# A change to a kernel

A Trainium2 kernel in Tile. Each change is traced through the code before it is run; then its result is given, and at the end why.

## The inputs

From the reference program:

~~~python
kernel_name = 'mk_gnn_preln_d2_gnn_r8_21e7b8'
~~~

The reference program's inputs, by name, type and shape:

~~~text
x: float32 [12500, 256]
src: int32 [200000]
dst: int32 [200000]
edge_weight: float32 [200000]
edge_weight1: float32 [200000, 1]
L0_gnn_weight: float32 [256, 256]
L1_gnn_Wq: float32 [256, 256]
L1_gnn_bq: float32 [256]
L1_gnn_Wk: float32 [256, 256]
L1_gnn_bk: float32 [256]
L1_gnn_Wv: float32 [256, 256]
L1_gnn_bv: float32 [256]
L1_gnn_Wo: float32 [256, 256]
L1_gnn_bo: float32 [256]
~~~

## The kernel

This version passes the check below. Parts that the changes do not touch are left out, as marked.

~~~python
import math
from contextlib import ExitStack
import concourse.bass as bass
from concourse import mybir
from concourse.masks import make_identity
F32 = mybir.dt.float32
I32 = mybir.dt.int32
U8 = mybir.dt.uint8
I16 = mybir.dt.int16
ALU = mybir.AluOpType
AF = mybir.ActivationFunctionType
AX = mybir.AxisListType
PSUM = bass.MemoryType.PSUM
DRAM = bass.MemoryType.DRAM
N, E, D, H, DH = 12500, 200000, 256, 8, 32
P = 128
G = 512
W = G // P
NG = (E + G - 1) // G
NBLK = (NG + P - 1) // P
TAIL = E - (NG - 1) * G
NPT = 3
NS = NPT * P
# ... lines 24 to 28 left out
HC = 4
# ... lines 30 to 34 left out
NBT = (NG + NB - 1) // NB
# ... lines 36 to 39 left out
OL, OU = 2, 3
PACE = N ** 0.5 / NG
END = NG + LAG + 6
# ... lines 43 to 45 left out
SW = 125
SCALE = float(DH) ** -0.5
def blk(g):
    return g // P, g % P
class Gnn:
    def __init__(self, tc, ins, out):
        self.tc, self.nc, self.i, self.out = tc, tc.nc, ins, out
    def consts(self, cp):
        nc = self.nc
        self.ident = cp.tile([P, P], F32, name="ident")
        make_identity(nc, self.ident)
        it = cp.tile([P, P], I32, name="it")
        nc.gpsimd.iota(it, pattern=[[1, P]], base=0, channel_multiplier=0)
        self.iof = cp.tile([P, P], F32, name="iof")
        nc.vector.tensor_copy(self.iof, it)
        ic = cp.tile([P, 1], I32, name="ic")
        nc.gpsimd.iota(ic, pattern=[[1, 1]], base=0, channel_multiplier=1)
        self.pcol = cp.tile([P, 1], F32, name="pcol")
        nc.vector.tensor_copy(self.pcol, ic)
        self.npcol = cp.tile([P, 1], F32, name="npcol")
        nc.vector.tensor_scalar(self.npcol, self.pcol, -1.0, None, op0=ALU.mult)
        self.trash = cp.tile([P, 1], F32, name="trash")
        nc.vector.tensor_scalar(self.trash, self.pcol, float(N), None, op0=ALU.add)
        self.lower = cp.tile([P, P], F32, name="lower")
        nc.vector.tensor_scalar(self.lower, self.iof, self.pcol, None, op0=ALU.is_lt)
        nb = NB * H
        self.selg = cp.tile([nb, NB], F32, name="selg")
        self.selh = cp.tile([nb, H], F32, name="selh")
        nc.vector.tensor_reduce(self.selg, self.ident[:nb, :nb].rearrange("p (g h) -> p g h", h=H), op=ALU.add, axis=AX.X)
        nc.vector.tensor_reduce(self.selh, self.ident[:nb, :nb].rearrange("p (g h) -> p h g", h=H), op=ALU.add, axis=AX.X)
        self.sort_consts(it, ic)
        self.eps = cp.tile([P, 1], F32, name="eps")
        nc.vector.memset(self.eps, EPS)
    def sort_consts(self, it, ic):
        nc, kp = self.nc, self.k0
        ev = kp.tile([P, 1], I32, name="ev")
        nc.vector.tensor_scalar(ev, ic, 1, None, op0=ALU.bitwise_and)
        self.sgn = kp.tile([P, 1], F32, name="sgn")
        nc.vector.tensor_scalar(self.sgn, ev, -2.0, 1.0, op0=ALU.mult, op1=ALU.add)
        gr = kp.tile([P, P], I32, name="gr")
        nc.vector.tensor_scalar(gr, it, 1, None, op0=ALU.logical_shift_right)
        nc.vector.tensor_tensor(gr, gr, it, op=ALU.bitwise_xor)
        self.turn = kp.tile([P, 7, P], F32, name="turn")
        for j in range(7):
            bt = kp.tile([P, P], I32, name="bt", bufs=2)
            nc.vector.tensor_scalar(bt, gr, j, 1, op0=ALU.logical_shift_right, op1=ALU.bitwise_and)
            nc.vector.tensor_scalar(self.turn[:, j], bt, -2.0, 1.0, op0=ALU.mult, op1=ALU.add)
        self.iop = self.tp.tile([P, G], F32, name="iop")[:, :P]
        nc.vector.tensor_copy(self.iop, self.iof)
    def load_group_rows(self, t, v, b, pad):
# ... lines 96 to 99 left out
        r = NG - 1 - b * P
# ... lines 101 to 104 left out
        if pad:
            nc.sync.dma_start(t[r:r + 1, TAIL:, None],
                              bass.AP(tensor=v.tensor, offset=v.offset + E - 1, ap=[[1, 1], [0, G - TAIL], [1, 1]]))
    def cols(self, rows, ng, outs):
        nc = self.nc
        pc = self.tp.tile([P, G], F32, name="tps", bufs=2).rearrange("p (w e) -> p w e", e=P)
        for w in range(W):
            nc.tensor.transpose(pc[:, w, :ng], rows[:ng, w * P:(w + 1) * P], self.ident[:ng, :ng])
        for o in outs:
            nc.scalar.copy(o[:, :ng, :].rearrange("p g w -> p w g"), pc[:, :, :ng])
    def prep_a(self, b):
        nc, cp, wp = self.nc, self.kp, self.wp
        ng = min(P, NG - b * P)
        si = wp.tile([P, G], I32, name="si", bufs=1)
        self.load_group_rows(si, self.i["src"], b, True)
        di = wp.tile([P, G], I32, name="di", bufs=1)
        self.load_group_rows(di, self.i["dst"], b, True)
        ei = wp.tile([P, G], F32, name="W")
        self.load_group_rows(ei, self.i["edge_weight"], b, False)
        if b < NPT:
            ki = wp.tile([P, G], I32, name="ki", bufs=1)
            nc.vector.tensor_scalar(ki, si, float(BIAS), None, op0=ALU.add)
            nc.vector.tensor_scalar(ki, ki, 14, None, op0=ALU.logical_shift_left)
            nc.vector.tensor_tensor(ki, ki, di, op=ALU.bitwise_or)
# ... lines 129 to 139 stand in the diff
        for j, c, o in ((4, PACE * (1 + 1e-5), -OL - 1), (5, PACE * (1 - 1e-5), OU)):
            v = gb[:, j:j + 1]
# ... lines 142 to 147 stand in the diff
        self.gb[b], self.gi[b] = gb, gi
        sf = wp.tile([P, G], F32, name="sf", bufs=1)
        nc.vector.tensor_copy(sf, si)
        ci = self.csi[b] = cp.tile([P, P, W], I32, name=f"ci{b}")
        if b < NPT:
            self.cols(sf, ng, [ci])
            return
        sh = wp.tile([P, G], I16, name="sh", bufs=1)
        nc.vector.tensor_copy(sh, si)
        nc.sync.dma_start(self.SR[:ng], sh[:ng])
        l0 = self.l0r = self.k0.tile([P, G], F32, name="l0r")
        nc.vector.tensor_scalar(l0, df, gb[:, 0:1], None, op0=ALU.subtract)
        self.csf, self.cl0, self.cew = [self.k0.tile([P, P, W], F32, name=f"c{k}") for k in range(3)]
        self.cols(sf, ng, [self.csf, ci])
        self.cols(l0, ng, [self.cl0])
        self.cols(ei, ng, [self.cew])
# ... lines 164 to 197 stand in the diff
                nc.tensor.transpose(ps[:, w * P:(w + 1) * P], t[:, w * P:(w + 1) * P], self.ident)
            return ps
        for k in range(1, 10):
            stage(1 << (k - 1), True)
            yield
            for j in range(k - 2, -1, -1):
                stage(1 << j)
                yield
        for k in range(10, 17):
            kt, vt = turned(K), turned(V)
            K = wp.tile([P, G], F32, name="K")
            nc.vector.tensor_tensor(K.rearrange("p (w e) -> p w e", e=P), kt.rearrange("p (w e) -> p w e", e=P),
                                    self.turn[:, k - 10][:, None, :].to_broadcast([P, W, P]), op=ALU.mult)
# ... lines 211 to 217 stand in the diff
            kt, vt = turned(K), turned(V)
            K = wp.tile([P, G], F32, name="K")
            nc.scalar.copy(K, kt)
            V = wp.tile([P, G], F32, name="W")
            nc.scalar.copy(V, vt)
            stage(G // 2, kp=kt, vp=vt)
            yield
            for j in range(7, -1, -1):
                stage(1 << j)
                yield
        k0 = self.k0
        dT = k0.tile([P, G], I32, name=f"dT{b}")
        ki = K.bitcast(I32)
        nc.vector.tensor_scalar(dT, ki, (1 << 14) - 1, None, op0=ALU.bitwise_and)
        sp = wp.tile([P, G], I32, name="sp", bufs=1)
        nc.vector.tensor_scalar(sp, ki, 14, None, op0=ALU.logical_shift_right)
# ... lines 234 to 236 left out
        nc.scalar.copy(eT, V)
        yield
        rows = turned(sf)
        bc = wp.tile([P, 1], F32, name="bc", bufs=1)
        nc.vector.tensor_reduce(bc, rows, op=ALU.min, axis=AX.X)
        nc.vector.memset(bc[0:1], float(BIAS))
        gs = k0.tile([P, 1], I32, name=f"gs{b}")
        nc.vector.tensor_scalar(gs, bc, -float(BIAS), None, op0=ALU.add)
        br = tp.tile([P, G], F32, name="tps", bufs=2)[:, :P]
        nc.tensor.transpose(br, bc.to_broadcast([P, P]), self.ident)
        bs = wp.tile([P, P], F32, name="bs", bufs=1)
        nc.scalar.copy(bs, br)
        sT = k0.tile([P, G], F32, name=f"sT{b}")
        nc.vector.tensor_tensor(sT.rearrange("p (w e) -> p w e", e=P), sf.rearrange("p (w e) -> p w e", e=P),
                                br[:, None, :].to_broadcast([P, W, P]), op=ALU.subtract)
        yield
# ... lines 253 to 259 left out
        nc.vector.tensor_scalar(fm[:, 2:3], bs[:, P - 1:], float(N - P + BIAS), None, op0=ALU.is_lt)
        nc.vector.tensor_scalar(fm[:, 3:4], fm[:, 1:2], float(P - 1), None, op0=ALU.is_gt)
        nc.vector.tensor_scalar(fm[:, 0:1], fm[:, 0:1], float(P), None, op0=ALU.is_gt)
# ... lines 263 to 265 left out
    def layernorm_relu(self, xt, h, r=P):
        mv = self.ln_stats(xt, r)
        sd = self.ln_root(mv, r)
        self.ln_scale(sd, mv, r)
        self.ln_norm(xt, h, sd, r)
    def ln_stats(self, xt, r):
        nc, wp = self.nc, self.wp
        st = wp.tile([P, 6], F32, name="st")
        nc.vector.bn_stats(st[:r], xt[:r])
        mv = wp.tile([P, 2], F32, name="mv", bufs=5)
        nc.vector.bn_aggr(mv[:r], st[:r])
        return mv
    def ln_root(self, mv, r):
        sd = self.wp.tile([P, 2], F32, name="sd", bufs=5)
        self.nc.scalar.activation(sd[:r, 0:1], mv[:r, 1:2], AF.Sqrt, bias=self.eps[:r])
        return sd
    def ln_scale(self, sd, mv, r):
        nc = self.nc
        nc.vector.reciprocal(sd[:r, 0:1], sd[:r, 0:1])
        nc.vector.scalar_tensor_tensor(sd[:r, 1:2], mv[:r, 0:1], -1.0, sd[:r, 0:1], op0=ALU.mult, op1=ALU.mult)
    def ln_norm(self, xt, h, sd, r):
        self.nc.scalar.activation(h[:r], xt[:r], AF.Relu, bias=sd[:r, 1:2], scale=sd[:r, 0:1])
# ... lines 288 to 319 stand in the diff
        cnt = wp.tile([P, W], F32, name="cnt", bufs=1)
        scr = wp.tile([P, P], F32, name="scr", bufs=1)
        for w in range(W):
            nc.vector.tensor_scalar(oh[:, w], self.iop, self.cl0[:, p, w:w + 1], self.cew[:, p, w:w + 1],
                                    op0=ALU.is_equal, op1=ALU.mult)
            nc.vector.scalar_tensor_tensor(scr, S[:, w], 1.0, self.lower, op0=ALU.mult, op1=ALU.mult,
                                           accum_out=cnt[:, w:w + 1])
        tr = wp.tile([P, W], F32, name="tr", bufs=1)
        nc.vector.tensor_scalar(tr, cnt, 0.0, self.trash, op0=ALU.is_gt, op1=ALU.mult)
        idx = wp.tile([P, W], I32, name="idx")
        nc.vector.tensor_tensor(idx, tr, self.csf[:, p], op=ALU.max)
        yield
        pct = self.bank().rearrange("p (w e) -> p w e", e=P)
        for w in range(W):
            nc.tensor.matmul(pct[:, w], oh[:, w], S[:, w], start=True, stop=True)
        ct = wp.tile([P, W, P], F32, name="ct", bufs=1)
        nc.scalar.copy(ct, pct)
        ms = wp.tile([P, W, D], F32, name="ms")
        for a in range(W // 2):
            pm = self.bank().rearrange("p (c d) -> p c d", d=D)
            for c in range(2):
# ... lines 341 to 354 stand in the diff
        def load(c):
            X[c] = wp.tile([P, HC, D], F32, name="xh", bufs=3)
            v, n = rows(self.i["x"], c)
            nc.sync.dma_start(X[c][:, :n], v)
            if N - (c * HC + n) * P < P and n < HC:
# ... lines 360 to 379 stand in the diff
            for k in range(2):
                nc.tensor.transpose(pt[:, k, :r], T[i]["h"][:r, k * P:(k + 1) * P], self.ident[:r, :r])
# ... lines 382 to 388 stand in the diff
            for k in range(2):
                nc.tensor.matmul(ph[:r], T[i]["ht"][:, k, :r], self.w0[:, k], start=(k == 0), stop=(k == 1))
        def put(i):
            c, j, r = tile_of(i)
            if j == 0:
                Y[c] = wp.tile([P, HC, D], F32, name="yh")
            nc.scalar.copy(Y[c][:r, j], T.pop(i)["ph"][:r])
            if j == HC - 1 or i == nt - 1:
                v, n = rows(self.HW, c)
# ... lines 398 to 410 stand in the diff
        b, p = blk(g)
        hg = self.hg[g] = self.wp.tile([P, W, D], F32, name="hg", bufs=PRE0 + 2)
        for w in range(W):
            nc.gpsimd.indirect_dma_start(out=hg[:, w], out_offset=None, in_=self.HW,
                                         in_offset=bass.IndirectOffsetOnAxis(ap=self.part[b][0][:, w * P + p:w * P + p + 1],
                                                                             axis=0))
    def onehot_s(self, g):
        b, p = blk(g)
        _, eT, sT, _, _ = self.part[b]
        oh = self.ohs[g] = self.wp.tile([P, W, P], F32, name="ohs")
        for w in range(W):
            c = slice(w * P + p, w * P + p + 1)
            self.nc.vector.tensor_scalar(oh[:, w], self.iop, sT[:, c], eT[:, c], op0=ALU.is_equal, op1=ALU.mult)
    def sum_s(self, g):
        nc = self.nc
        b, p = blk(g)
        oh, hg = self.ohs.pop(g), self.hg.pop(g)
        pg = self.pgs[g] = self.bank()[:, :D]
# ... lines 429 to 432 left out
        self.wn.pop(g - 1, None)
    def window_s(self, g):
        b, p = blk(g)
        v = self.base[g] = self.nc.sync.value_load(self.part[b][3][p:p + 1, 0:1], min_val=0, max_val=N - 1)
        tw = self.tw[g] = self.wp.tile([P, D], F32, name="tw", bufs=4)
        self.nc.sync.dma_start(tw, self.A[b][bass.ds(v, P), :])
    def carry_s(self, g):
        if g % P < P - 1:
            wn = self.wn[g] = self.wp.tile([P, D], F32, name="wn")
            self.nc.scalar.copy(wn, self.pgs[g])
    def store_s(self, g):
        nc = self.nc
        ws = self.wp.tile([P, D], F32, name="ws", bufs=4)
        nc.vector.tensor_add(ws, self.pgs.pop(g), self.tw.pop(g))
        v = self.base.pop(g)
        to = ws
        if blk(g)[0] == NPT - 1:
# ... lines 450 to 452 left out
        nc.sync.dma_start(self.A[1 + blk(g)[0]][bass.ds(v, P), :], to)
    def project_s(self, t):
        nc, wp, tp, X = self.nc, self.wp, self.tp, self.X
        def turn(X):
            X["pt"] = tp.tile([P, 2, P], F32, name="pt", bufs=1)
            for k in range(2):
                nc.tensor.transpose(X["pt"][:, k], X["h"][:, k * P:(k + 1) * P], self.ident)
        def mult(X):
            X["kv"] = tp.tile([P, G], F32, name="tps", bufs=2)
            for k in range(2):
                nc.tensor.matmul(X["kv"], X["ht"][:, k], self.wkv[:, k], start=(k == 0), stop=(k == 1))
        def stats(X):
            X["mv"] = self.ln_stats(X["x"], P)
        def root(X):
            X["sd"] = self.ln_root(X["mv"], P)
        def scale(X):
            self.ln_scale(X["sd"], X["mv"], P)
        def norm(X):
            X["h"] = wp.tile([P, D], F32, name="h", bufs=3)
            self.ln_norm(X["x"], X["h"], X["sd"], P)
        def turned(X):
            X["ht"] = wp.tile([P, 2, P], F32, name="ht", bufs=3)
            nc.scalar.copy(X["ht"], X["pt"])
            nc.sync.dma_start(self.HT[:, :, bass.ds(X["base"], P)], X["ht"])
        def put(X):
            kv = wp.tile([P, G], F32, name="K")
            nc.vector.tensor_add(kv, X["kv"], self.bias.rearrange("p a d -> p (a d)"))
            nc.sync.dma_start(self.KV[bass.ds(X["base"], P), :], kv)
        for f, k in ((turn, 3), (mult, 4), (stats, 0), (root, 0), (scale, 1), (norm, 2), (turned, 3), (put, 4)):
            if t - 1 - k in X:
                f(X[t - 1 - k])
        X.pop(t - 5, None)
    def init_table(self, k, eng):
# ... lines 486 to 489 left out
        for j in range(ZC):
            s = slice(j * n, (j + 1) * n)
            yield lambda s=s: eng.dma_start(tv[:, s], xv[:, s])
    def zero_agg(self, z, eng):
# ... lines 494 to 497 left out
        for j in range(0, q, nz):
            n = min(nz, q - j)
            yield lambda j=j, n=n: eng.dma_start(av[:, j * w:(j + n) * w], z[:, :n * w])
        yield lambda: eng.dma_start(self.AG[P * q:], z[:m, :w])
    def prep_b(self):
        nc, cp, wp = self.nc, self.kp, self.wp
        self.wt = {}
        for n in ("q", "k", "v", "o"):
            raw = wp.tile([P, 2, D], F32, name="wraw", bufs=1)
            nc.sync.dma_start(raw, self.i["L1_gnn_W" + n].rearrange("(a p) i -> p a i", p=P))
            pw = self.bank().rearrange("p (c d) -> p c d", d=D)
            for k in range(2):
                for a in range(2):
                    nc.tensor.transpose(pw[:, k, a * P:(a + 1) * P], raw[:, a, k * P:(k + 1) * P], self.ident)
# ... lines 512 to 516 left out
            else:
                t = cp.tile([P, 2, D], F32, name="wt" + n, bufs=1)
                self.wt[n] = t
                o = t
            nc.scalar.copy(o, pw)
        self.bias = self.wk.tile([P, 2, D], F32, name="bias", bufs=1)
        self.bo = cp.tile([P, D], F32, name="bo")
        self.bq = cp.tile([P, D], F32, name="bq")
        for k, n in enumerate(("k", "v", "q", "o")):
            v = self.i["L1_gnn_b" + n]
            nc.sync.dma_start({"q": self.bq, "o": self.bo}[n] if k > 1 else self.bias[:, k], bass.AP(tensor=v.tensor, offset=v.offset, ap=[[0, P], [1, D]]))
    def rows(self, t, c, n):
        return t[:NR0].rearrange("(p j) d -> p j d", p=P)[:, c * n:(c + 1) * n]
    def project(self):
        nc, wp, tp = self.nc, self.wp, self.tp
        for i in range(NQ):
# ... lines 533 to 540 left out
            pt = tp.tile([P, 2, P], F32, name="pt", bufs=2)
            for k in range(2):
                nc.tensor.transpose(pt[:, k, :r], h[:r, k * P:(k + 1) * P], self.ident[:r, :r])
            ht = wp.tile([P, 2, P], F32, name="ht")
# ... lines 545 to 556 left out
    def query_mult(self, i):
        r = min(P, N - i * P)
        t, ps = self.qh.pop(i), self.tp.tile([P, 2, D], F32, name="pq", bufs=3)[:r, 0]
# ... lines 560 to 562 left out
    def query_put(self, i):
        r = min(P, N - i * P)
        o = self.wp.tile([P, D], F32, name="qo", bufs=1)
        self.nc.vector.tensor_add(o[:r], self.qp.pop(i), self.bq[:r])
        self.nc.sync.dma_start(self.Q[i * P:i * P + r], o[:r])
    def out_load(self, i):
        nc, wp = self.nc, self.wp
# ... lines 570 to 573 left out
        nc.sync.dma_start(x[:r], self.A[NPT][i * P:i * P + r])
        self.ot[i] = dict(a=a, x=x)
    def out_norm(self, i):
        T, r = self.ot[i], min(P, N - i * P)
        T["an"] = self.wp.tile([P, D], F32, name="an", bufs=1)
        self.normed(T["a"], T["an"], r)
    def normed(self, a, an, r):
        nc, wp = self.nc, self.wp
        s = wp.tile([P, H], F32, name="os", bufs=2)
        nc.vector.tensor_scalar(s[:r], a[:r, D:], 1e-30, None, op0=ALU.max)
        nc.vector.reciprocal(s[:r], s[:r])
        nc.vector.tensor_tensor(an[:r].rearrange("p (h d) -> p h d", h=H), a[:r, :D].rearrange("p (h d) -> p h d", h=H),
                                s[:r, :, None].to_broadcast([r, H, DH]), op=ALU.mult)
    def out_turn(self, i):
        T, r = self.ot[i], min(P, N - i * P)
        T["at"] = self.wp.tile([P, 2, P], F32, name="at", bufs=1)
        self.normed_cols(T["an"], T["at"], r)
    def normed_cols(self, an, at, r):
        nc = self.nc
        pt = self.tp.tile([P, 2, D], F32, name="pq", bufs=3)[:, 0].rearrange("p (k e) -> p k e", k=2)
        for k in range(2):
            nc.tensor.transpose(pt[:, k, :r], an[:r, k * P:(k + 1) * P], self.ident[:r, :r])
        nc.scalar.copy(at[:, :, :r], pt[:, :, :r])
    def out_mult(self, i):
        T, r = self.ot[i], min(P, N - i * P)
        T["po"] = self.mixed(T["at"], r)
    def out_add(self, i):
        T, r = self.ot[i], min(P, N - i * P)
# ... lines 602 to 608 left out
    def out_store(self, i):
        r = min(P, N - i * P)
        self.nc.sync.dma_start(self.out[i * P:i * P + r], self.ot.pop(i)["o"][:r])
    def load_prev_rows(self, t, v, b):
# ... lines 613 to 620 left out
        else:
            r = NG - 1 - b * P
# ... lines 623 to 625 left out
            nc.sync.dma_start(t[r:r + 1, TAIL + 1:, None],
                              bass.AP(tensor=v.tensor, offset=v.offset + E - 1,
                                      ap=[[1, 1], [0, G - TAIL - 1], [1, 1]]))
    def prep_s(self, b):
        nc, wp = self.nc, self.wp
        ng = min(P, NG - b * P)
        df, gb = self.df[b], self.gb[b]
        base, last = gb[:, 1:2], gb[:, 2:3]
        pi = wp.tile([P, G], I32, name="pi", bufs=1)
# ... lines 635 to 638 left out
        nc.vector.tensor_scalar(sl, df, base, None, op0=ALU.subtract)
        bad = wp.tile([P, G], F32, name="bad", bufs=1)
        nc.vector.tensor_scalar(bad, sl, float(QW - 1), None, op0=ALU.is_gt)
# ... lines 642 to 644 left out
        nc.sync.dma_start(self.SL[b * P:b * P + ng], su[:ng])
        top = wp.tile([P, 1], F32, name="top")
        nc.vector.tensor_sub(top, last, base)
# ... lines 648 to 650 left out
        nc.vector.tensor_scalar(t, sl, 0.0, float(QW), op0=ALU.is_equal, op1=ALU.mult)
        isl = wp.tile([P, G], F32, name="isl", bufs=1)
        nc.vector.tensor_scalar(isl, sl, top, ne, op0=ALU.is_equal, op1=ALU.mult)
        nc.vector.tensor_tensor(t, t, sl, op=ALU.max)
        nc.vector.scalar_tensor_tensor(sl, sl, float(QW + 1), isl, op0=ALU.subtract, op1=ALU.mult)
        nc.vector.tensor_sub(sl, sl, t)
        self.nsl[b] = self.kp.tile([P, P, W], F32, name=f"nsl{b}")
        self.cols(sl, ng, [self.nsl[b]])
        mk = wp.tile([P, G + 4], F32, name="mk", bufs=1)
        nc.vector.tensor_tensor(t, pf, df, op=ALU.not_equal)
        nc.vector.tensor_scalar(mk[:, :G], t, NEG, None, op0=ALU.mult)
        nc.vector.memset(mk[:, 0:1], NEG)
        nc.vector.memset(mk[:, G:], NEG)
        nc.sync.dma_start(self.MK[b * P:b * P + ng], mk[:ng])
        nc.sync.dma_start(self.PD[b * 2 * P:(b + 1) * 2 * P].rearrange("(p c) -> p c", c=2), gb[:, 1:3])
        nc.vector.tensor_tensor(t, pf, df, op=ALU.is_gt)
        nc.vector.tensor_tensor(bad, bad, t, op=ALU.max)
        late = wp.tile([P, 2], F32, name="late")
        nc.vector.memset(late, 0.0)
        nc.vector.tensor_tensor(late[:ng, 0:1], base[:ng], gb[:ng, 6:7], op=ALU.not_equal)
        nc.vector.tensor_reduce(late[:, 1:2], bad, op=ALU.max, axis=AX.X)
        nc.vector.tensor_tensor(self.fl[:, b, 1:2], late[:, 0:1], late[:, 1:2], op=ALU.max)
        if b < NPT:
# ... lines 674 to 679 stand in the diff
        b, p = blk(g)
        i = g % SB
        if i == 0:
            ns = min(SB, NG - g)
            sl = wp.tile([QW, SB, G], U8, name="slt")
            nc.sync.dma_start(sl[:, :ns].rearrange("p g e -> p (g e)"),
                              bass.AP(tensor=self.SL.tensor, offset=self.SL.offset + g * G, ap=[[0, QW], [1, ns * G]]))
            self.sb[g // SB] = sl
        sl = self.sb[g // SB]
        qt = wp.tile([QW, D], F32, name="qt", bufs=PRE + 2)
        lo = max(0, int((PACE * max(0, g - OL - 1)) ** 2) - 2)
        hi = min(N - 1, int((PACE * (g + OU)) ** 2) + 2)
        assert min(NQ, QL + (max(g - PRE, 0) + QS - 1) // QS) * P >= min(N, hi + QW)
        v = self.base[g] = nc.sync.value_load(self.gi[b][p:p + 1, 6:7], min_val=lo, max_val=hi)
        nc.sync.dma_start(qt, self.Q[bass.ds(v, QW), :])
        kv = wp.tile([P, W, 2 * D], F32, name="kvt", bufs=LAG + PRE + 1)
        for w in range(W):
            nc.gpsimd.indirect_dma_start(out=kv[:, w], out_offset=None, in_=self.KV,
                                         in_offset=bass.IndirectOffsetOnAxis(ap=self.csi[b][:, p, w:w + 1], axis=0))
        self.ld[g] = qt, sl[:, i], kv
    def onehot_t(self, g):
        nc = self.nc
        oht = self.wp.tile([QW, W, P], F32, name="oht")
        sl = self.ld[g][1].rearrange("p (w e) -> p w e", w=W)
        nc.scalar.activation(oht, sl, AF.Abs, bias=self.npcol[:QW])
        nc.scalar.activation(oht, oht, AF.Relu, bias=1.0, scale=-1.0)
        self.oht[g] = oht
    def onehot(self, g):
# ... lines 708 to 710 left out
        for w in range(W):
            nc.scalar.activation(oh[:, w], self.iof[:, :MA], AF.Abs, bias=self.nsl[b][:, p, w:w + 1])
        nc.scalar.activation(oh, oh, AF.Relu, bias=1.0, scale=-1.0)
        self.oh[g] = oh
    def similarity(self, g):
        nc, wp, tp = self.nc, self.wp, self.tp
        i = g % NB
        qt, _, kv = self.ld[g]
        oht = self.oht.pop(g)
# ... lines 720 to 728 left out
        nc.vector.tensor_reduce(sim[:, :, i, :], pr.rearrange("p w (h d) -> p w h d", h=H), op=ALU.add, axis=AX.X)
    def softmax_steps(self, k):
        nc, wp, tp = self.nc, self.wp, self.tp
        nb = min(NB, NG - k * NB)
        R = nb * H
        T = {}
        def masks():
            mk = T["mk"] = wp.tile([NB * H, G + 4], F32, name="mkt", bufs=1)
            nc.sync.dma_start(mk[:R], bass.AP(tensor=self.MK.tensor, offset=self.MK.offset + k * NB * (G + 4),
                                              ap=[[G + 4, nb], [0, H], [1, G + 4]]))
        def to_rows():
            sim = self.sim.pop(k)
            ps = T["ps"] = tp.tile([P, G], F32, name="ps", bufs=1)
            for w in range(W):
                nc.tensor.transpose(ps[:R, w * P:(w + 1) * P], sim[:, w, :nb].rearrange("p g h -> p (g h)"), self.ident)
        def fwd():
            f = T["f"] = wp.tile([NB * H, G], F32, name="f", bufs=1)
            nc.vector.tensor_tensor_scan(f[:R], T["mk"][:R, :G], T["ps"][:R], NEG, op0=ALU.add, op1=ALU.max)
        def bwd():
            m = T["m"] = wp.tile([NB * H, G], F32, name="m", bufs=1)
            nc.vector.tensor_tensor_scan(m[:R, ::-1], T["mk"][:R, 1:G + 1][:, ::-1], T["f"][:R, ::-1], NEG,
                                         op0=ALU.add, op1=ALU.max)
        def sub():
            nc.vector.tensor_sub(T["f"][:R], T["ps"][:R], T["m"][:R])
            w = T["w"] = wp.tile([NB * H, NB, 2], F32, name="pmw", bufs=2)
            nc.vector.tensor_tensor(w[:R], self.selg[:R, :, None].to_broadcast([R, NB, 2]),
                                    T["m"][:R, None, ::G - 1].to_broadcast([R, NB, 2]), op=ALU.mult)
        def exp():
            e = T["e"] = wp.tile([NB * H, G], F32, name="e", bufs=1)
            nc.scalar.activation(e[:R], T["f"][:R], AF.Exp, scale=SCALE)
        def ends():
            pe = T["pe"] = tp.tile([P, G], F32, name="ps", bufs=1)[:H, :NB * 2]
            nc.tensor.matmul(pe, self.selh[:R], T["w"][:R].rearrange("p g c -> p (g c)"), start=True, stop=True)
        def ends_out():
            nc.scalar.copy(self.pm[:, k * NB * 2:(k + 1) * NB * 2], T["pe"])
        def to_cols():
            pp = T["pp"] = tp.tile([P, W, NB, H], F32, name="pp", bufs=2)
            for w in range(W):
                nc.tensor.transpose(pp[:, w, :nb].rearrange("p g h -> p (g h)"), T["e"][:R, w * P:(w + 1) * P],
                                    self.ident[:R, :R])
        def evac():
            pb = wp.tile([P, W, NB, H], F32, name="pb")
            nc.scalar.copy(pb[:, :, :nb], T["pp"][:, :, :nb])
            self.pb[k] = T["pp"], pb
        return masks, to_rows, fwd, bwd, sub, exp, to_cols, evac, ends, ends_out
    def sums(self, g):
        pv = self.pv[g] = self.wp.tile([P, W, D + H], F32, name="pv", bufs=2)
        self.nc.scalar.copy(pv[:, :, D:], self.pb[g // NB][1][:, :, g % NB])
    def weigh(self, g):
        kv, pv = self.ld.pop(g)[2], self.pv[g]
        self.nc.vector.tensor_tensor(pv[:, :, :D].rearrange("p w (h d) -> p w h d", h=H),
                                     kv[:, :, D:].rearrange("p w (h d) -> p w h d", h=H),
                                     self.pb[g // NB][0][:, :, g % NB, :, None].to_broadcast([P, W, H, DH]), op=ALU.mult)
    def aggregate(self, g):
        nc, wp, tp = self.nc, self.wp, self.tp
        oh, pv = self.oh.pop(g), self.pv.pop(g)
        pg = tp.tile([P, D + H], F32, name="pg", bufs=2)[:MA]
        ne = TAIL if g == NG - 1 else G
# ... lines 787 to 791 left out
    def store_agg(self, g):
# ... lines 793 to 797 left out
        nc.scalar.copy(ag[:, i], self.pg.pop(g))
        nc.sync.dma_start(self.AG[bass.ds(self.base.pop(g), QW), :], ag[:QW, i])
# ... lines 800 to 802 left out
        self.ld, self.sim, self.pb, self.oht, self.oh, self.pv, self.pg = {}, {}, {}, {}, {}, {}, {}
# ... lines 804 to 859 left out
    def merge_steps(self):
        nc, wp, tp = self.nc, self.wp, self.tp
# ... lines 862 to 865 left out
        T = {}
# ... lines 867 to 873 left out
        def rows(k):
# ... lines 875 to 982 left out
    def output(self):
        nc, wp, tp = self.nc, self.wp, self.tp
        X, AN, O, AT = {}, {}, {}, {}
        def head(i):
# ... lines 987 to 1000 left out
            pt = tp.tile([P, 2, P], F32, name="ptc", bufs=2)
# ... lines 1002 to 1030 left out
    def flags(self):
        nc, wp = self.nc, self.wp
        r = wp.tile([P, 2], F32, name="flr")
        nc.vector.tensor_reduce(r, self.fl.rearrange("p b c -> p c b"), op=ALU.max, axis=AX.X)
        pt = self.tp.tile([P, 2, P], F32, name="pt", bufs=1)[:2, 0]
        nc.tensor.transpose(pt, r, self.ident)
        m = wp.tile([2, 1], F32, name="flm")
        nc.vector.tensor_reduce(m, pt, op=ALU.max, axis=AX.X)
# ... lines 1039 to 1042 left out
    def edge_cols(self, i, names):
        nc, wp = self.nc, self.wp
        out = []
        for n, v, dt in names:
            t = wp.tile([SW, 1], dt, name="e" + n, bufs=1)
            nc.sync.dma_start(t, v[bass.ds(i * SW, SW)][:, None])
            out.append(t)
        return out
    def gather(self, name, tab, idx, width):
        t = self.wp.tile([SW, width], F32, name=name, bufs=1)
        self.nc.gpsimd.indirect_dma_start(out=t, out_offset=None, in_=tab,
                                          in_offset=bass.IndirectOffsetOnAxis(ap=idx[:, 0:1], axis=0))
        return t
    def row_of(self, col):
        pt = self.tp.tile([SW, SW], F32, name="prow", bufs=1)
        self.nc.tensor.transpose(pt, col.to_broadcast([SW, SW]), self.ident[:SW, :SW])
        return pt
    def same(self, idx):
        nc, wp = self.nc, self.wp
# ... lines 1062 to 1067 left out
        nc.vector.scalar_tensor_tensor(scr, S, 1.0, self.lower[:SW, :SW], op0=ALU.mult, op1=ALU.mult, accum_out=cnt)
        nc.vector.tensor_scalar(cnt, cnt, 0.0, self.trash[:SW], op0=ALU.is_gt, op1=ALU.mult)
        first = wp.tile([SW, 1], I32, name="sfirst", bufs=1)
        nc.vector.tensor_tensor(first, cnt, f, op=ALU.max)
        return S, first
    def add_rows(self, tab, S, first, val, width):
# ... lines 1074 to 1077 left out
        nc.scalar.copy(t, ps)
        nc.gpsimd.indirect_dma_start(out=tab, out_offset=bass.IndirectOffsetOnAxis(ap=first[:, 0:1], axis=0),
                                     in_=t, in_offset=None, compute_op=ALU.add)
    def rest_l0(self):
        tc, nc, I = self.tc, self.nc, self.i
        with tc.tile_pool(name="ws", bufs=1) as self.wp, \
                tc.tile_pool(name="ps", bufs=1, space=PSUM) as self.tp:
            for f in self.init_table(NPT, nc.sync):
                f()
            with tc.For_i(0, E // SW, 1) as i:
                si, di, ew = self.edge_cols(i, (("s", I["src"], I32), ("d", I["dst"], I32), ("w", I["edge_weight"], F32)))
                msg = self.gather("sx", self.HW, di, D)
                nc.vector.tensor_scalar(msg, msg, ew, None, op0=ALU.mult)
                S, first = self.same(si)
                self.add_rows(self.A[NPT], S, first, msg, D)
    def rest_l1(self):
        tc, nc, I = self.tc, self.nc, self.i
        with tc.tile_pool(name="ws", bufs=1) as self.wp, \
                tc.tile_pool(name="ps", bufs=1, space=PSUM) as self.tp:
# ... lines 1097 to 1106 left out
            with tc.For_i(0, E // SW, 1) as i:
                si, di = self.edge_cols(i, (("s", I["src"], I32), ("d", I["dst"], I32)))
                q = self.gather("sq", self.Q, di, D)
                kv = self.gather("skv", self.KV, si, 2 * D)
                old = self.gather("sm", self.MT, di, H)
                nc.vector.tensor_mul(q, q, kv[:, :D])
                sim = wp.tile([SW, H], F32, name="ssim")
                nc.vector.tensor_reduce(sim, q.rearrange("p (h d) -> p h d", h=H), op=ALU.add, axis=AX.X)
                nc.sync.dma_start(self.SS[bass.ds(i * SW, SW), :], sim)
                S, first = self.same(di)
                nc.vector.tensor_scalar(S, S, 1.0, -NEG, op0=ALU.subtract, op1=ALU.mult)
                new = wp.tile([SW, H], F32, name="snew")
                for hh in range(H):
                    t = wp.tile([SW, SW], F32, name="smx")
                    nc.vector.tensor_tensor(t, self.row_of(sim[:, hh:hh + 1]), S, op=ALU.add)
                    nc.vector.tensor_reduce(new[:, hh:hh + 1], t, op=ALU.max, axis=AX.X)
                nc.vector.tensor_tensor(new, new, old, op=ALU.max)
                nc.gpsimd.indirect_dma_start(out=self.MT, out_offset=bass.IndirectOffsetOnAxis(ap=first[:, 0:1], axis=0),
                                             in_=new, in_offset=None)
            with tc.For_i(0, E // SW, 1) as i:
                si, di = self.edge_cols(i, (("s", I["src"], I32), ("d", I["dst"], I32)))
                kv = self.gather("skv", self.KV, si, 2 * D)
                m = self.gather("sm", self.MT, di, H)
                sim = wp.tile([SW, H], F32, name="ssim")
                nc.sync.dma_start(sim, self.SS[bass.ds(i * SW, SW), :])
                nc.vector.tensor_sub(sim, sim, m)
                pv = wp.tile([SW, D + H], F32, name="spv")
                nc.scalar.activation(pv[:, D:], sim, AF.Exp, scale=SCALE)
                nc.vector.tensor_tensor(pv[:, :D].rearrange("p (h d) -> p h d", h=H),
                                        kv[:, D:].rearrange("p (h d) -> p h d", h=H),
                                        pv[:, D:][:, :, None].to_broadcast([SW, H, DH]), op=ALU.mult)
                S, first = self.same(di)
                self.add_rows(self.AG, S, first, pv, D + H)
    def layer0(self):
        tc, nc = self.tc, self.nc
        ET = mybir.EngineType
        with tc.tile_pool(name="k0", bufs=1) as self.k0, tc.tile_pool(name="w0", bufs=2) as self.wp, \
                tc.tile_pool(name="p0", bufs=1, space=PSUM) as self.tp:
# ... lines 1145 to 1147 left out
            self.consts(self.kp)
            self.w0 = self.k0.tile([P, 2, D], F32, name="w0")
            self.ld, self.part, self.hg, self.ohs, self.pgs, self.wn, self.tw, self.base, self.X = [{} for _ in range(9)]
            fill = list(self.init_table(0, nc.sync)) + [
                lambda k=k: nc.sync.dma_start(self.A[k][N:], self.zrow) for k in range(NPT + 1)]
            fill2 = list(self.zero_agg(self.z[:, :D + H], nc.sync))
            todo = {}
            def at(t, *fs):
                todo.setdefault(t, []).extend(fs)
            for b in range(NBLK):
                at(162 + 20 * b, lambda b=b: self.prep_s(b))
            at(140, lambda: nc.sync.dma_start(self.Q[N:], self.zrow))
            at(141, lambda: nc.sync.dma_start(self.KV[N:], self.z[:, :2 * D]))
            at(248, self.prep_b)
            at(300, self.flags)
            def fills(n):
                for _ in range(n):
                    if fill:
# ... lines 1166 to 1174 stand in the diff
                        if next(f, self) is self:
# ... lines 1176 to 1185 stand in the diff
                        if live is not None and next(live, self) is self:
                            live = None
                            if gs and gs[0] + 1 < NG:
                                self.load_l0(gs[0] + 1)
                    if s > 0:
                        fills(2)
                    s += 1
                for g in range(PRE0):
                    self.load_s(g)
                self.onehot_s(0)
                for g in range(2):
                    self.window_s(g)
                job, quota = None, 0.0
                for t in range(NS + 6):
# ... lines 1200 to 1205 stand in the diff
                            self.load_s(t + PRE0)
                        if t + 1 < NS:
                            self.onehot_s(t + 1)
                    if 0 < t <= NS:
                        self.carry_s(t - 1)
                    if job is not None and p > 3:
                        quota += 1.14
                        while quota >= 1.0:
                            quota -= 1.0
                            if next(job, self) is self:
                                job, quota = None, 0.0
                                break
                    if t < NS and p >= 1 and t + 2 < (b + 1) * P:
                        self.window_s(t + 2)
                    if 0 < t <= NS:
# ... lines 1221 to 1229 left out
                    if t >= 130 and t % 2 == 0 and fill2:
                        fill2.pop(0)()
                assert job is None and not fill and not fill2
    def run(self, hook=lambda k, n: None):
        tc, nc = self.tc, self.nc
        SP = mybir.EngineType.SP
        self.df, self.gb, self.gi, self.csi, self.nsl = {}, {}, {}, {}, {}
        with ExitStack() as es:
            cp = es.enter_context(tc.tile_pool(name="c", bufs=1))
            self.dp = es.enter_context(tc.tile_pool(name="dram", bufs=1, space=DRAM))
            self.kp = cp
# ... lines 1241 to 1243 left out
            self.SR = self.dp.tile([NG - NS, G], I16, name="SR")
            self.HW = self.dp.tile([N, D], F32, name="HW")
            self.SL = self.dp.tile([NG, G], U8, name="SL")
            self.MK = self.dp.tile([NG, G + 4], F32, name="MK")
            self.PD = self.dp.tile([NBLK * 2 * P], F32, name="PD")
            self.PR = self.dp.tile([2 * NG, D + H], F32, name="PR")
# ... lines 1250 to 1252 left out
            self.fl = cp.tile([P, NBLK, 2], F32, name="fl")
            self.pm = cp.tile([H, NBT * NB * 2], F32, name="pm")
            self.A = [self.dp.tile([N + P, D], F32, name=f"acc{k}") for k in range(NPT + 1)]
            with tc.tile_pool(name="wk", bufs=1) as self.wk:
                self.layer0()
                hook(self, "l0")
                with tc.If(self.flag(0) > 0):
                    self.rest_l0()
                    with tc.tile_pool(name="wB", bufs=2) as self.wp, \
                            tc.tile_pool(name="pB", bufs=1, space=PSUM) as self.tp:
                        self.project()
            hook(self, "b")
            with tc.tile_pool(name="w1", bufs=2) as self.wp, tc.tile_pool(name="p1", bufs=1, space=PSUM) as self.tp:
# ... lines 1266 to 1269 left out
            with tc.If(self.flag(1) > 0):
                self.rest_l1()
                hook(self, "m")
                with tc.tile_pool(name="w3", bufs=3) as self.wp, tc.tile_pool(name="p3", bufs=1, space=PSUM) as self.tp:
# ... lines 1274 to 1296 left out
~~~

## The check

Each version is built for the chip and then run in the instruction-level simulator with its race detector on. The run must end, and the outputs must be finite and agree with the reference within bounds. A version can fail by a data race, a semaphore race, a deadlock, NaN or inf, wrong values, a read of memory that it has not written, or a refusal by the build. The simulator fills memory that was never written with NaN and refuses most reads of bytes that still belong to an earlier tile. Tile gives a tile its slot at its first write; tiles of one tag take their slots in the order in which the code first writes them, while other ready work may be reordered; a deadlock over slots is found when the kernel is built.

## Change 1, to the kernel above

~~~diff
--- before.py
+++ after.py
@@ -129,11 +129,15 @@
             K = wp.tile([P, G], F32, name="K")
             nc.vector.tensor_scalar(K, ki.bitcast(F32), self.sgn, None, op0=ALU.mult)
             self.KW = K, ei
+        self.raw = si, di, ei
+    def prep_c(self, b):
+        nc, cp, wp = self.nc, self.kp, self.wp
+        ng = min(P, NG - b * P)
+        si, di, ei = self.raw
         df = self.k0.tile([P, G], F32, name=f"df{b}")
         nc.vector.tensor_copy(df, di)
         self.df[b] = df
         gb = cp.tile([P, 7], F32, name=f"gb{b}")
-        nc.vector.tensor_scalar(gb[:, 0:1], df[:, 0:1], float(N - P), None, op0=ALU.min)
         nc.vector.tensor_copy(gb[:, 1:2], df[:, 0:1])
         nc.vector.tensor_copy(gb[:, 2:3], df[:, G - 1:G])
         nc.vector.tensor_scalar(gb[:, 3:4], df[:, 0:1], 1.0, None, op0=ALU.add)
@@ -142,6 +146,7 @@
             nc.vector.tensor_scalar(v, self.pcol, c, c * (b * P + o), op0=ALU.mult, op1=ALU.add)
             nc.vector.tensor_scalar(v, v, 0.0, None, op0=ALU.max)
             nc.vector.tensor_scalar(v, v, v, None, op0=ALU.mult)
+        nc.vector.tensor_scalar(gb[:, 0:1], df[:, 0:1], gb[:, 4:5], float(N - P), op0=ALU.max, op1=ALU.min)
         nc.vector.tensor_scalar(gb[:, 6:7], df[:, 0:1], gb[:, 4:5], gb[:, 5:6], op0=ALU.max, op1=ALU.min)
         gi = cp.tile([P, 7], I32, name=f"gi{b}")
         nc.vector.tensor_copy(gi, gb)
@@ -164,34 +169,35 @@
     def sort(self, b):
         nc, wp, tp = self.nc, self.wp, self.tp
         K, V = self.KW
-        def halves(t, d, flip):
-            if flip:
-                v = t.rearrange("p (n m) -> p n m", m=2 * d)
-                return v[:, :, :d], v[:, :, d:][:, :, ::-1]
-            v = t.rearrange("p (n c m) -> p n c m", c=2, m=d)
-            return v[:, :, 0], v[:, :, 1]
-        def stage(d, flip=False, kp=None, vp=None):
+        def halves(v, flip):
+            return v[:, :, 0], v[:, ::-1, 1] if flip else v[:, :, 1]
+        def stage(d, flip=False, kp=None, vp=None, rows=False):
             nonlocal K
-            a, c = halves(K, d, flip)
-            n = G // (2 * d)
+            e = d if rows else G // (2 * d)
+            n = G // (2 * e)
+            def pairs(t):
+                return t.rearrange("p (n c m) -> p n c m", c=2, m=e)
+            a, c = halves(pairs(K), flip)
             if kp is None:
-                kp = tp.tile([P, G], F32, name="kp", bufs=1)[:, :G // 2].rearrange("p (n m) -> p n m", m=d)
+                kp = tp.tile([P, G], F32, name="kp", bufs=1)[:, :G // 2].rearrange("p (n m) -> p n m", m=e)
                 nc.scalar.copy(kp, c)
             else:
-                kp = halves(kp, d, flip)[1]
+                kp = halves(pairs(kp), flip)[1]
             if vp is None:
                 vp = tp.tile([P, G], F32, name="vp", bufs=1)
                 nc.scalar.copy(vp, V)
-            m = wp.tile([P, G // 2], I32, name="m").rearrange("p (n m) -> p n m", m=d)
+            m = wp.tile([P, G // 2], I32, name="m").rearrange("p (n m) -> p n m", m=e)
             nc.vector.tensor_tensor(m, a, kp, op=ALU.is_gt)
             K = wp.tile([P, G], F32, name="K")
-            lo, hi = halves(K, d, flip)
+            lo, hi = halves(pairs(K), flip)
             nc.vector.tensor_tensor(lo, a, kp, op=ALU.min)
             nc.vector.tensor_tensor(hi, a, kp, op=ALU.max)
-            va, vc = halves(V, d, flip)
-            pa, pc = halves(vp, d, flip)
-            nc.vector.copy_predicated(va, m, pc)
-            nc.vector.copy_predicated(vc, m, pa)
+            v, p = pairs(V), pairs(vp)
+            if flip:
+                nc.vector.copy_predicated(v[:, :, 0], m, p[:, ::-1, 1])
+                nc.vector.copy_predicated(v[:, ::-1, 1], m, p[:, :, 0])
+            else:
+                nc.vector.copy_predicated(v, m[:, :, None, :].to_broadcast([P, n, 2, e]), p[:, :, ::-1])
         def turned(t):
             ps = tp.tile([P, G], F32, name="tps", bufs=2)
             for w in range(W):
@@ -211,7 +217,7 @@
             V = wp.tile([P, G], F32, name="W")
             nc.scalar.copy(V, vt)
             for j in range(k - 10, -1, -1):
-                stage(1 << j, vp=vt if j == k - 10 else None)
+                stage(1 << j, vp=vt if j == k - 10 else None, rows=True)
                 yield
             if k == 16:
                 break
@@ -288,32 +294,19 @@
     def load_l0(self, g):
         nc, wp = self.nc, self.wp
         b, p = blk(g)
-        v = nc.sync.value_load(self.gi[b][p:p + 1, 0:1], min_val=0, max_val=N - P)
-        xt = wp.tile([P, D], F32, name="xt")
-        nc.sync.dma_start(xt, self.i["x"][bass.ds(v, P), :])
+        v = nc.sync.value_load(self.gi[b][p:p + 1, 0:1], min_val=int((PACE * (g - OL - 1)) ** 2) - 2, max_val=N - P)
+        hw = wp.tile([P, D], F32, name="hw")
+        nc.sync.dma_start(hw, self.HW[bass.ds(v, P), :])
         sr = wp.tile([P, W, P], I16, name="sr")
         nc.sync.dma_start(sr.rearrange("p w e -> p (w e)"),
                           bass.AP(tensor=self.SR.tensor, offset=self.SR.offset + p * G, ap=[[0, P], [1, G]]))
-        self.ld[g] = xt, sr
+        self.ld[g] = hw, sr
     def bank(self):
         return self.tp.tile([P, G], F32, name="pg", bufs=2)
     def group_l0(self, g):
         nc, wp = self.nc, self.wp
         p = blk(g)[1]
-        xt, sr = self.ld.pop(g)
-        h = wp.tile([P, D], F32, name="h", bufs=3)
-        self.layernorm_relu(xt, h)
-        pt = self.tp.tile([P, 2, P], F32, name="pt", bufs=1)
-        for k in range(2):
-            nc.tensor.transpose(pt[:, k], h[:, k * P:(k + 1) * P], self.ident)
-        ht = wp.tile([P, 2, P], F32, name="ht", bufs=3)
-        nc.scalar.copy(ht, pt)
-        ph = self.bank()[:, :D]
-        for k in range(2):
-            nc.tensor.matmul(ph, ht[:, k], self.w0[:, k], start=(k == 0), stop=(k == 1))
-        hw = wp.tile([P, D], F32, name="hw")
-        nc.scalar.copy(hw, ph)
-        yield
+        hw, sr = self.ld.pop(g)
         S = wp.tile([P, W, P], F32, name="S", bufs=1)
         nc.vector.tensor_tensor(S, sr, self.csf[:, p, :, None].to_broadcast([P, W, P]), op=ALU.is_equal)
         oh = wp.tile([P, W, P], F32, name="oh0", bufs=1)
@@ -341,14 +334,17 @@
                 nc.tensor.matmul(pm[:, c], ct[:, 2 * a + c], hw, start=True, stop=True)
             nc.scalar.copy(ms[:, 2 * a:2 * a + 2], pm)
         for w in range(W):
+            yield
             nc.gpsimd.indirect_dma_start(
                 out=self.A[0], out_offset=bass.IndirectOffsetOnAxis(ap=idx[:, w:w + 1], axis=0),
                 in_=ms[:, w], in_offset=None, compute_op=ALU.add)
-        yield
     def hidden(self):
         nc, wp, tp = self.nc, self.wp, self.tp
         nt = (N + P - 1) // P
-        X, Y, T = {}, {}, {}
+        X, Y, T, M, R = {}, {}, {}, {}, {}
+        nch = (nt + HC - 1) // HC
+        chunks = list(range(nch - 2, nch)) + list(range(nch - 2))
+        seq = [i for c in chunks for i in range(c * HC, min(nt, (c + 1) * HC))]
         def rows(t, c):
             n = min(HC * P, N - c * HC * P) // P
             return t[c * HC * P:(c * HC + n) * P].rearrange("(k p) d -> p k d", p=P), n
@@ -360,20 +356,34 @@
                 nc.sync.dma_start(X[c][:N % P, n], self.i["x"][N - N % P:N])
         def tile_of(i):
             return divmod(i, HC) + (min(P, N - i * P),)
+        def last(i):
+            return i % HC == HC - 1 or i == nt - 1
         def stats(i):
             c, j, r = tile_of(i)
-            if j == 0 and (c + 2) * HC < nt:
-                load(c + 2)
-            T[i] = {"mv": self.ln_stats(X[c][:, j], r)}
+            if j == 0:
+                M[c] = wp.tile([P, HC, 2], F32, name="mv4")
+            k = chunks.index(c) + 1
+            if j == 1 and k < nch:
+                load(chunks[k])
+            st = wp.tile([P, 6], F32, name="st")
+            nc.vector.bn_stats(st[:r], X[c][:r, j])
+            nc.vector.bn_aggr(M[c][:r, j], st[:r])
+            T[i] = {}
         def root(i):
-            r = tile_of(i)[2]
-            T[i]["sd"] = self.ln_root(T[i]["mv"], r)
+            c, j, r = tile_of(i)
+            if last(i):
+                R[c] = wp.tile([P, HC, 2], F32, name="sd4")
+                nc.scalar.activation(R[c][:, :j + 1, 0], M[c][:, :j + 1, 1], AF.Sqrt, bias=self.eps)
         def scale(i):
-            self.ln_scale(T[i]["sd"], T[i]["mv"], tile_of(i)[2])
+            c, j, r = tile_of(i)
+            if last(i):
+                m, a = M[c][:, :j + 1], R[c][:, :j + 1]
+                nc.vector.reciprocal(a[:, :, 0], a[:, :, 0])
+                nc.vector.scalar_tensor_tensor(a[:, :, 1], m[:, :, 0], -1.0, a[:, :, 0], op0=ALU.mult, op1=ALU.mult)
         def norm(i):
             c, j, r = tile_of(i)
             h = T[i]["h"] = wp.tile([P, D], F32, name="h", bufs=3)
-            self.ln_norm(X[c][:, j], h, T[i]["sd"], r)
+            nc.gpsimd.tensor_scalar(h[:r], X[c][:r, j], R[c][:r, j, 0:1], R[c][:r, j, 1:2], op0=ALU.mult, op1=ALU.add)
         def turn(i):
             r = tile_of(i)[2]
             pt = T[i]["pt"] = tp.tile([P, 2, P], F32, name="pt", bufs=1)
@@ -382,7 +392,7 @@
         def turned(i):
             r = tile_of(i)[2]
             ht = T[i]["ht"] = wp.tile([P, 2, P], F32, name="ht", bufs=3)
-            nc.scalar.copy(ht[:, :, :r], T[i]["pt"][:, :, :r])
+            nc.scalar.activation(ht[:, :, :r], T[i]["pt"][:, :, :r], AF.Relu)
         def mult(i):
             r = tile_of(i)[2]
             ph = T[i]["ph"] = self.bank()[:, :D]
@@ -398,13 +408,13 @@
                 nc.sync.dma_start(v, Y[c][:, :n])
                 if r < P:
                     nc.sync.dma_start(self.HW[N - r:N], Y[c][:r, n])
-        load(0)
-        load(1)
-        fs = ((turn, 4), (mult, 5), (stats, 0), (scale, 2), (root, 1), (norm, 3), (turned, 4), (put, 5))
-        for s in range(nt + 5):
+        load(chunks[0])
+        q = HC + 1
+        fs = ((turn, q + 1), (mult, q + 2), (norm, q), (scale, 1), (stats, 0), (root, 0), (turned, q + 1), (put, q + 2))
+        for s in range(nt + q + 2):
             for f, k in fs:
                 if 0 <= s - k < nt:
-                    f(s - k)
+                    f(seq[s - k])
             yield
     def load_s(self, g):
         nc = self.nc
@@ -674,6 +684,8 @@
             return
         nc.vector.tensor_scalar(bad, self.l0r, float(P - 1), None, op0=ALU.is_gt)
         nc.vector.tensor_tensor(bad, bad, t, op=ALU.max)
+        nc.vector.tensor_scalar(t, self.l0r, 0.0, None, op0=ALU.is_lt)
+        nc.vector.tensor_tensor(bad[:ng], bad[:ng], t[:ng], op=ALU.max)
         nc.vector.tensor_reduce(self.fl[:, b, 0:1], bad, op=ALU.max, axis=AX.X)
     def load_l1(self, g):
         nc, wp = self.nc, self.wp
@@ -1166,9 +1178,12 @@
                         fill.pop(0)()
             with tc.manual_schedule(engines={ET.SP, ET.PE, ET.DVE, ET.Activation, ET.Pool}):
                 self.prep_a(0)
+                self.KS = self.sort(0)
+                next(self.KS)
+                self.prep_c(0)
                 nc.sync.dma_start(self.w0, self.i["L0_gnn_weight"].rearrange("(k p) o -> p k o", p=P))
                 fills(2)
-                rest = [self.sort(0), self.hidden()]
+                rest = [self.KS, self.hidden()]
                 s, gs, live = 0, [], None
                 while rest or live:
                     for f in list(rest):
@@ -1176,10 +1191,12 @@
                             rest.remove(f)
                     if s == 3:
                         self.prep_a(NPT)
+                        self.prep_c(NPT)
+                    if s == 18:
                         for g in range(NS, NS + 2):
                             self.load_l0(g)
                         gs = list(range(NS, NG))
-                    if s > 10:
+                    if s > 20:
                         if live is None and gs:
                             g = gs.pop(0)
                             live = self.group_l0(g)
@@ -1200,6 +1217,7 @@
                     b, p = blk(t)
                     if p == 2 and b + 1 < NPT:
                         self.prep_a(b + 1)
+                        self.prep_c(b + 1)
                         job = self.sort(b + 1)
                     if t < NS:
                         if t + PRE0 < NS:
~~~

### Trace

1. Hunks in order.
- prep_a: split. `self.raw = si, di, ei`; the new prep_c makes df, gb, gi, csi. gb column 0 becomes max(df, gb4) min N-P.
- sort: `halves`/`stage` get a bit-reversed layout (`e = G // (2 * d)`) or `rows=True`; one wide `copy_predicated`.
- row stages k=10..16 pass `rows=True`.
- load_l0/group_l0: the window is read from `self.HW` into tag hw instead of from x; the norm and matmul go; yields move before each scatter.
- hidden: chunk order `chunks`, new tags mv4 and sd4, batched root/scale, norm on GpSimd, Relu moved into `turned`, new lags.
- prep_s: flag for l0r < 0.
- layer0: sort's first step before prep_c(0); loads at s == 18, groups from s > 20.

2. Split of prep_a. Does sort spoil anything prep_c reads? `next(self.KS)` swaps inside V, which is ei, but prep_c reads ei only in `self.cols(ei, ng, [self.cew])`, after the b < NPT return. Block 3 has no sort, so its ei is intact. si and di are not written by sort. The tiles that prep_c takes over from prep_a (si, di, ei) are set by the `self.raw` line.

3. gb column 0. `gb[:, 4:5]` is a [P,1] pointer and the other scalar an immediate, both legal on VectorE. It is computed after column 4. Fractional when the clamp bites? Then df[:,0] lies below it, l0r is negative, and the new `is_lt` flag, limited to `:ng`, raises the fallback. For g=384, PACE = 111.803/391 = 0.28594; 381·PACE squared is about 11868, and the 1e-5 factor puts gb4 a little above that, so min_val (minus 2) is below the loaded value.

4. Sort, logical index = physical index with 9 bits reversed. d=1: e=256, n=1, pairs i with i+256, physical bit 8, logical bit 0. d=256: e=1, logical bit 8. With flip, logical bits 0..j all invert; physically c and all the n bits above it invert and m stays: `v[:, ::-1, 1]`. The mask belongs to n of the first half: v[n,0] takes p[rev n,1], and v[rev n,1] takes p[n,0]. Both match.

5. Without flip, the mask broadcasts over c and `p[:, :, ::-1]` swaps c, so both halves exchange where m is true. p is the only PSUM tensor input. Row stages use e=1..64 within each 128-column block, across partitions. The k=16 break leaves only group membership fixed, and the later sums over 512 edges do not need an order inside a group. Sound.

6. HW window. Does a load read rows not yet stored? nt=98, nch=25, `chunks` starts 23, 24: tiles 92..97, rows 11776..12499. The lowest window row is about 11866, the highest 12372+127=12499. q=5; `put` has lag 7, so seq 5 is stored at s=12. Loads are traced at s=18, after it, and HW is a Tile tensor, so the read follows those writes. Covered.

7. xh slots, bufs=3: X[23], X[24] (loaded at seq 1), X[0] (seq 5), X[1] at s=7. X[1] needs X[23]'s slot, whose last reader is norm(seq 3) at s=8, later in code. Cycle? The SP load waits on a Pool instruction. That norm needs R[23] (scaled at s=4) and the h slot freed by turn(seq 0) at s=6; neither needs SP work behind the load. Next trip: s=11 wants X[24], last read at s=10. No cycle visible.

8. Batched root/scale timing. Chunk 23: root s=3, scale s=4, norms s=5..8. Chunk 24: seq 4, 5; root s=5, scale s=6, norms s=9, 10. Chunk 0: root s=9, norms from s=11. R[0] at s=9 can take R[23]'s slot, last read s=8. Scale always precedes norm.

9. Who writes the bytes that batched root reads? Writes: `nc.vector.bn_aggr(M[c][:r, j], st[:r])`. Read: `nc.scalar.activation(R[c][:, :j + 1, 0], M[c][:, :j + 1, 1], AF.Sqrt, bias=self.eps)`, on all 128 partitions. For chunk 23 r=128 for all four tiles: complete. For chunk 24, tile 97 has r = 12500 - 97·128 = 84. At s=5, `last(97)` holds with j=1, so the activation reads M[24][84:128, 1, 1]. Only partitions 0..83 of j=1 were written. No memset of mv4 is printed, and M[c] is made inside this changed `stats`, so no left-out line fills it.

10. Could older bytes make that harmless? mv4 is a new tag with two slots. M[24] is the second tile of the tag. If it takes the second slot, those bytes have never been written and hold NaN. If it takes the first, freed by scale(seq 3) at s=4 just before stats(seq 4), partitions 84..127 still belong to M[23], and such a read is refused. Either way the read is illegal, on every schedule.

11. Does it reach the output? norm uses `R[c][:r, j, ...]` with r=84, so the bad lanes are not consumed there. However `scale` also runs over all partitions: `reciprocal(a[:, :, 0], a[:, :, 0])` and the `scalar_tensor_tensor` on `m[:, :, 0]`, again touching rows 84..127. The removed `ln_root(..., r)` and `ln_scale(..., r)` were cut to `:r`. The results could stay right, yet the read itself is an offence the check names.

12. Remaining places. GpSimd norm has X, R and h in SBUF; the Trainium skill's ban on PSUM for that engine is respected. Relu after transpose equals Relu before it. `ht[:, :, :r]` is cut to r. group_l0 keeps hw until its last matmul; load of 386 follows the end of group 384, so two hw slots suffice. p0 keeps its eight banks (tps 2, pg 2, kp, vp, pt, iop).

13. Weighing: sort, window and slot order hold on the printed lines. The one certain fault is the full-partition Sqrt over chunk 24's mv4 tile at s=5, 44 partitions of which nobody wrote. The forecast is that the simulator stops there as a read of unwritten or stale bytes; a report as NaN on the way is the nearest alternative, and a pass needs the dead lanes to go unnoticed.

Verdict before the run: it reads memory that it has not written, or goes out of bounds (chance of passing: 10 in 100).

### Result

The version read memory that it had not written, or went out of bounds.

~~~text
RuntimeError: Attempt to read data for sbuf tensor mv4_342 (id: 75) accessed memory that's partially uninitialized
~~~

## Trying a fix

Step 9 of the trace found this fault: `mv4_342` is a tile of tag mv4, and M[24] is only partly initialized because tile 97 has r = 84. A memset before its first `bn_aggr` supplies the missing rows for both `root` and `scale`.

~~~diff
--- before.py
+++ after.py
@@ -363,4 +363,6 @@
             if j == 0:
                 M[c] = wp.tile([P, HC, 2], F32, name="mv4")
+                if (c + 1) * HC > nt:
+                    nc.vector.memset(M[c], 0.0)
             k = chunks.index(c) + 1
             if j == 1 and k < nch:
~~~

Only chunk 24 meets 25 * 4 > 98, so its 128 partitions are filled before statistics overwrite the live rows. The dead lanes hold zero variance, and EPS keeps their reciprocal finite. The tile takes its slot at the same place in the code, with no added space. Remaining risk lies in faults that the early stop hid: the new sort layout, the HW windows or the flag for negative l0r. None is visible on the printed lines. Chance of passing: 84 in 100.

The patched version passed the check.

The run confirms that mv4's missing rows were the fault and that one memset suffices; the patched version was not run on a chip. The patch cures the fault for the check, keeps the whole change and adds one VectorE instruction. It changes only lanes whose results `norm` never reads. Handling tile 97's column apart, cut to `:r`, in both `root` and `scale` should also do (not run). That EPS keeps the reciprocal finite rests on a left-out line for its value.

## Why change 1 failed

The rule comes from the check and the message: a ScalarE or VectorE read of unwritten bytes like this one is refused, even where the result is unused. Before the change, `self.ln_root(T[i]["mv"], r)` and `self.ln_scale(...)` cut every read to the rows that `ln_stats` had written. By the code a chip's output would be unharmed, since `norm` reads only `R[c][:r, j, ...]` (not run).

On a chip. Only the checker objects to this; by the code and the pages no harm to the result on a chip follows (not run).

The trace in hindsight. Step 9 decided it, and its arithmetic holds. Step 11 named the second reader, `scale`, correctly, and its point that the bad lanes stay unconsumed by `norm` holds too.

Of step 10's two branches, the message fits the slot that was never written; the stale-slot branch is likely not what happened.

The patched version passed with the sort, the window rows and the slots as changed, so the simulator found no fault in what steps 2 to 8 and 12 weighed, though no run tested any of these hunks alone. Step 5's claim about sums without order inside a group rested partly on left-out lines of `sum_s`.

To carry over. When per-tile operations cut to `:r` are batched into one operation over all partitions, check the chunk that holds the short last tile: in a ScalarE or VectorE operation like those in `root` and `scale`, every lane read needs a writer, even if its result is dropped later.
